# A change to a kernel

A Trainium2 kernel in raw Bass. Each change is traced through the code before it is run; then its result is given, and at the end why.

## The inputs

From the reference program:

~~~python
kernel_name = 'mk_metaformer_d4_conv_nchw256_r4_2789e0'
~~~

The reference program's inputs, by name, type and shape:

~~~text
x: float32 [4, 64, 16, 16]
L0_conv_W: float32 [64, 64]
L0_conv_b: float32 [64]
L0_ffn_Wr: float32 [64, 8]
L0_ffn_br: float32 [8]
L0_ffn_W1: float32 [8, 64, 128]
L0_ffn_b1: float32 [8, 128]
L0_ffn_W2: float32 [8, 128, 64]
L0_ffn_b2: float32 [8, 64]
L0_ffn_gamma: float32 [64]
L0_ffn_beta: float32 [64]
L1_conv_w1: float32 [64, 64, 1, 1]
L1_conv_b1: float32 [64]
L1_conv_w3: float32 [64, 64, 3, 3]
L1_conv_b3: float32 [64]
L1_conv_w5: float32 [64, 64, 5, 5]
L1_conv_b5: float32 [64]
L1_conv_wq: float32 [32, 64, 1, 1]
L1_conv_bq: float32 [32]
L1_conv_wk: float32 [32, 64, 1, 1]
L1_conv_bk: float32 [32]
L1_conv_wv: float32 [64, 64, 1, 1]
L1_conv_bv: float32 [64]
L1_conv_sigma: float32 []
L1_conv_ca_w1: float32 [4, 64, 1, 1]
L1_conv_ca_w2: float32 [64, 4, 1, 1]
L1_conv_sa_w: float32 [1, 2, 7, 7]
L1_conv_tail_w: float32 [64, 128, 1, 1]
L1_conv_tail_b: float32 [64]
L1_ffn_Wg: float32 [64, 8]
L1_ffn_bg: float32 [8]
L1_ffn_W1: float32 [8, 64, 256]
L1_ffn_b1: float32 [8, 256]
L1_ffn_W2: float32 [8, 256, 64]
L1_ffn_b2: float32 [8, 64]
L2_conv_conv_w: float32 [64, 256]
L2_conv_gamma: float32 [64]
L2_conv_beta: float32 [64]
L2_ffn_gate_w: float32 [64, 8]
L2_ffn_gate_b: float32 [8]
L2_ffn_W1: float32 [8, 64, 128]
L2_ffn_b1: float32 [8, 128]
L2_ffn_W2: float32 [8, 128, 64]
L2_ffn_b2: float32 [8, 64]
L3_conv_Wk: float32 [64, 64]
L3_conv_bk: float32 [64]
L3_conv_Wq: float32 [64, 64]
L3_conv_bq: float32 [64]
L3_conv_Wv: float32 [64, 64]
L3_conv_bv: float32 [64]
L3_conv_Wr: float32 [64, 64]
L3_conv_br: float32 [64]
L3_conv_w_dw: float32 [64, 2]
L3_ffn_gate_w: float32 [64, 8]
L3_ffn_gate_b: float32 [8]
L3_ffn_W1: float32 [8, 64, 128]
L3_ffn_b1: float32 [8, 128]
L3_ffn_W2: float32 [8, 128, 64]
L3_ffn_b2: float32 [8, 64]
~~~

## The kernel

This version passes the check below. Parts that the changes do not touch are left out, as marked.

~~~python
import math
import numpy as np
import concourse.bass as bass
from concourse import mybir
from contextlib import ExitStack
BATCH, CH, SIDE = 4, 64, 16
PIX = SIDE * SIDE
HALVES, INNER = 2, BATCH // 2
PART = HALVES * CH
COLS = INNER * PIX
TILES = COLS // 128
EXPERTS, TOP_K = 8, 2
HIDDEN = [128, 256, 128, 128]
PAD_SIDE = SIDE + 4
TAPS = 25
LEVELS = 3
LN_EPS = [1e-6, 1e-5, 1e-5, 1e-6, 1e-5, 1e-6, 1e-5, 1e-6, 1e-5]
def pack_plan():
    plan = {
        "first": [("center", 128), ("average", 128), ("eps6", 1), ("eps5", 1), ("minus_one", 1), ("pad", 1)],
        "l0": [("identity", 128), ("W", 128), ("b_row", 64), ("router", 16), ("router_b", 8), ("e_b1", 8),
               ("e_b2", 8), ("gamma", 1), ("beta", 1), ("rank", 64)],
# ... lines 23 to 39 left out
def metaformer(nc, a):
    F32, F16, BF16 = mybir.dt.float32, mybir.dt.float16, mybir.dt.bfloat16
    ALU, ACT, AX = mybir.AluOpType, mybir.ActivationFunctionType, mybir.AxisListType.X
    mm, tr = nc.tensor.matmul, nc.tensor.transpose
    act = nc.scalar.activation
    V, G = nc.vector, nc.gpsimd
    SPANS, WIDTHS = pack_plan()
    with ExitStack() as ctx:
        def sb(name, shape, dt=F32):
            return ctx.enter_context(nc.sbuf_tensor(name, shape, dt))
        def sem(name):
            return ctx.enter_context(nc.semaphore(name))
        both = [ctx.enter_context(nc.psum_tensor(f"banks{2 * i}{2 * i + 1}", [128, 1024], F32)) for i in range(2)]
        bank = [both[i // 2][:, (i % 2) * 512:(i % 2 + 1) * 512] for i in range(4)]
        bank += [ctx.enter_context(nc.psum_tensor(f"bank{i}", [128, 512], F32)) for i in range(4, 8)]
# ... lines 55 to 70 left out
        gauss = sb("gauss", [128, 2 * 2 * PIX])
        squares = sb("squares", [PART, COLS])
        log_var = sb("log_var", [PART, COLS])
        rstd = sb("rstd", [PART, COLS])
        normed = 3 * [sb(f"normed{k}", [PART, COLS]) for k in range(3)]
        x = [x_in] + (3 * [sb(f"x{k}", [PART, COLS]) for k in range(3)])[:8]
        split_x = [sb(f"split_x{h}", [128, COLS], F16) for h in range(HALVES)]
        padded = [sb(f"padded{h}", [128, INNER * PAD_SIDE * PAD_SIDE], F16) for h in range(HALVES)]
        hidden = [sb(f"hidden{i}", [128, 2 * COLS]) for i in range(3)]
        last_wide = sb("last_wide", [PART, COLS])
        term_odd = sb("term_odd", [PART, COLS])
        total_odd = sb("total_odd", [PART, COLS])
        term = [sb(f"term{i}", [PART, COLS]) for i in range(2)]
        total = sb("total", [PART, COLS])
        def P(p, name):
            o, w = SPANS[p][name]
            return pack[p][:, o:o + w]
        def chunk(t, j):
            return t[:, j * PIX:(j + 1) * PIX]
        def tile(t, i):
            return t[:, i * 128:(i + 1) * 128]
        names = """act_chain ao_ps att_exp att_in att_ps attn bn_ab bn_out bn_ps bn_rstd bn_stats bn_var borders_zero c_tok
            ca_cl ca_e ca_h ca_in ca_r ca_s cbam_done conv_done conv_loaded conv_out conv_split ctx_ps
            ctx_sb dist dve_chain e_key e_lev field_bias final_ps first_loaded gated_c gauss_loaded haar
            k_ps l0_exp l0_exp_in l0_loaded l0_mixed l0_q l0_relu l0_rn l0_rs2 l0_sim l0_simsq l0_t
            l0_t_rows l0_term l0_x1b l0_xn l1_loaded l2_loaded l3_loaded lap_ps lap_sb ln_centered ln_out
            ln_rstd ln_squared ln_variance mix_ps mix_w moe_gelu moe_hidden moe_term moe_total moe_wide
            moe_y moe_y_sb neg_scale nonlocal_in out_stored pool_chain pool_setup q_exp q_in q_ps q_sb qc_ps
            qc_sb qk_done qk_lin qk_sb qk_sq route_exp route_logits route_logits0 route_parts route_rows
            route_shift route_transposed sa_bc sa_cl sa_exp sa_in sa_map sa_ps small_loaded split_hi
            split_lo tail toeplitz_loaded tok_a tok_d tok_ps usum_ready v3_ps v3_rows v_hi v_lo v_rows
            v_rows_ps vtok vtok_ps w0_ps x_loaded x_ready z_ps w1_loaded0 w1_loaded1 w1_loaded2 w1_loaded3
            w2_loaded0 w2_loaded1 w2_loaded2 w2_loaded3 w1_split0 w1_split1 w1_split2 w1_split3""".split()
        S = {n: sem(n) for n in names}
        block = ctx.enter_context(nc.Block())
        @block.sync
        def _(sp):
            sp.dma_start(x_in[:, :], a["x"]).then_inc(S["x_loaded"], 16)
            sp.dma_start(pack["l0"][:, :], a["pack_l0"]).then_inc(S["l0_loaded"], 16)
            sp.dma_start(stage[0][:, :], a["w1_0"]).then_inc(S["w1_loaded0"], 16)
            sp.dma_start(w2[0][:, :], a["w2_0"]).then_inc(S["w2_loaded0"], 16)
            sp.dma_start(conv5[:, :], a["conv5"]).then_inc(S["conv_loaded"], 16)
            sp.dma_start(conv3[:, :], a["conv3"]).then_inc(S["conv_loaded"], 16)
            sp.dma_start(conv1[:, :], a["conv1"]).then_inc(S["conv_loaded"], 16)
            sp.dma_start(stage[1][:, :], a["w1_1"]).then_inc(S["w1_loaded1"], 16)
            sp.dma_start(w2[1][:, :], a["w2_1"]).then_inc(S["w2_loaded1"], 16)
            sp.dma_start(toeplitz[:, :], a["toeplitz"]).then_inc(S["toeplitz_loaded"], 16)
            sp.dma_start(pack["l2"][:, :], a["pack_l2"]).then_inc(S["l2_loaded"], 16)
            sp.dma_start(gauss[:, :], a["gauss"]).then_inc(S["gauss_loaded"], 16)
            for l in (2, 3):
                sp.dma_start(stage[l][:, :], a[f"w1_{l}"]).then_inc(S[f"w1_loaded{l}"], 16)
                sp.dma_start(w2[l][:, :], a[f"w2_{l}"]).then_inc(S[f"w2_loaded{l}"], 16)
            sp.dma_start(pack["l3"][:, :], a["pack_l3"]).then_inc(S["l3_loaded"], 16)
            for j in range(INNER):
                sp.wait_ge(S["x_ready"], 2 * 8 + j + 1 - 2)
                sp.dma_start(a["out"][:, j * PIX:(j + 1) * PIX], chunk(x[8], j)).then_inc(S["out_stored"], 16)
            sp.wait_ge(S["out_stored"], 32)
        mixer = [sb(f"mixer{i}", [128, COLS]) for i in range(6)]
        rs2, qnorm, lognorm, rnorm, unit, t_rows = mixer
# ... lines 130 to 146 left out
        neg_scale = sb("neg_scale", [128, 1])
        sig2 = sb("sig2", [128, 1])
        stats = sb("stats", [128, 4])
        R = [sb(f"R{h}", [96, COLS]) for h in range(2)]
        L = [sb(f"L{h}", [96, COLS]) for h in range(2)]
        simil, attn = relu_sim, sq_sim
        v_rows = sb("v_rows", [128, 8 * 65])
        ca_relu = sb("ca_relu", [8, 4])
        ca_in = sb("ca_in", [8, 2])
# ... lines 156 to 167 left out
        Z = sb("Z", [128, 8])
# ... lines 169 to 182 left out
        SETUP = 10
        NE = EXPERTS
        def grid(ap):
            return ap.rearrange("p (y x) -> p y x", x=SIDE)
        pads = [padded[h][:, :].rearrange("p (b y x) -> p b y x", b=INNER, y=PAD_SIDE) for h in range(2)]
        def spread_to(ap, n):
            g = ap.shape[1]
            return ap.unsqueeze(2).broadcast_to([ap.shape[0], g, n])
        def repeat(ap, n):
            return ap.unsqueeze(1).broadcast_to([ap.shape[0], n, ap.shape[1]])
        def g8(ap):
            return ap.rearrange("p (g e) -> p g e", e=8)
        class Steps:
            def __init__(self, eng, name):
                self.eng, self.sem, self.n = eng, S[name], 0
            def mark(self, ins):
                ins.then_inc(self.sem, 1)
                self.n += 1
                return self.n
            def link(self, ins):
                self.mark(ins)
                self.eng.wait_ge(self.sem, self.n)
        def x_count(k, j):
            return 2 * (k - 1) + j + 1
        fc_of = [h // 128 for h in HIDDEN]
        unit_base = [sum(NE * fc_of[i] for i in range(l)) for l in range(4)]
        LN_FFN = [1, 4, 6, 8]
        TRANSPOSE_AT = 4
        @block.tensor
        def _(pe):
            def norm(k, src, ready):
                for j in range(INNER):
                    ready(j)
                    mm(bank[4 + j][:, 0:PIX], P("first", "center"), chunk(src, j), start=True, stop=True)\
                        .then_inc(S["ln_centered"], 1)
                for j in range(INNER):
                    pe.wait_ge(S["ln_squared"], 2 * k + j + 1)
                    mm(bank[6 + j][:, 0:PIX], P("first", "average"), chunk(squares, j), start=True, stop=True)\
                        .then_inc(S["ln_variance"], 1)
            def x_ready(k):
                return lambda j: pe.wait_ge(S["x_ready"], x_count(k, j))
            def experts(l, k):
                fc, base = fc_of[l], unit_base[l]
                if l:
                    pe.wait_ge(S["ln_out"], 2 * k + 2)
                    pe.wait_ge(S[f"l{l}_loaded"], 16)
                    for i in range(TILES):
                        last = mm(bank[7][:, i * 16:(i + 1) * 16], tile(normed[k], i), P(f"l{l}", "router"),
                                  start=True, stop=True)
                    last.then_inc(S["route_logits"], 1)
                pe.wait_ge(S["split_lo"], 4 * (l + 1))
                pe.wait_ge(S["split_hi"], 4 * (l + 1))
                pe.wait_ge(S[f"w1_split{l}"], 2)
                pe.wait_ge(S[f"w2_loaded{l}"], 16)
                units = NE * fc
                def wide_at(e):
                    return max(TRANSPOSE_AT + 1 + e // 2, fc * (e - 1) + 1)
                def wide(e):
                    if e == 0:
                        pe.wait_ge(S["route_rows"], l)
                    if e >= 2:
                        pe.wait_ge(S["moe_term"], NE * (l - 1) + e - 1)
                    mm(bank[6 + e % 2][:, :], select[0:48, e * 128:(e + 1) * 128], rows[0:48, :],
                       start=True, stop=True).then_inc(S["moe_wide"], 1)
                def down(v):
                    e, f = divmod(v, fc)
                    pe.wait_ge(S["moe_gelu"], base + v + 1)
                    if f == 0 and e >= 2:
                        pe.wait_ge(S["moe_y_sb"], (NE - 1) * l + e - 1)
                    for h in range(HALVES):
                        last = mm(bank[4 + e % 2][64 * h:64 * h + 64, :],
                                  w2[l][:, (f * NE + e) * CH:(f * NE + e + 1) * CH],
                                  hidden[v % 3][:, h * 512:(h + 1) * 512], start=f == 0, stop=f == fc - 1)
                    last.then_inc(S["moe_y"], 1)
                for u in range(units):
                    e, f = divmod(u, fc)
                    if u >= 2:
                        pe.wait_ge(S["moe_gelu"], base + u - 1)
                    at = e * HIDDEN[l] + f * 128
                    for h in range(HALVES):
                        out = both[u % 2][:, h * 512:(h + 1) * 512]
                        mm(out, w1_hi[l][:, at:at + 128], split_x[h][:, :], start=True, stop=False)
                        last = mm(out, w1_lo[l][:, at:at + 128], split_x[h][:, :], start=False, stop=True)
                    last.then_inc(S["moe_hidden"], 1)
                    if u:
                        down(u - 1)
                    if l and u == TRANSPOSE_AT:
                        pe.wait_ge(S["route_parts"], l)
                        for i in range(TILES):
                            last = tr(bank[7][0:48, :].bitcast(BF16)[:, i * 128:(i + 1) * 128],
                                      parts[:, i * 48:(i + 1) * 48], ident16[:, :])
                        last.then_inc(S["route_transposed"], 1)
                    for e in range(NE if l else 0):
                        if wide_at(e) == u:
                            wide(e)
                for e in range(NE if l else 0):
                    if wide_at(e) >= units:
                        wide(e)
                down(units - 1)
            pe.wait_ge(S["first_loaded"], 16)
            norm(0, x[0], lambda j: pe.wait_ge(S["x_loaded"], 16))
            pe.wait_ge(S["l0_loaded"], 16)
            pe.wait_ge(S["ln_out"], 2)
            for i in range(TILES):
                last = mm(tile(bank[4], i), tile(normed[0], i), P("l0", "W"), start=True, stop=True)
            last.then_inc(S["l0_t"], 1)
            for j in range(INNER):
                pe.wait_ge(S["l0_xn"], j + 1)
                for h in range(HALVES):
                    for m in range(2):
                        at = j * PIX + m * 128
                        last = mm(bank[2 * j + h][:, m * PIX:(m + 1) * PIX], unit[64 * h:64 * h + 64, at:at + 128],
                                  chunk(unit, j)[64 * h:64 * h + 64, :], start=True, stop=True)
                    last.then_inc(S["l0_sim"], 1)
            pe.wait_ge(S["l0_t_rows"], 1)
            for j in range(INNER):
                pe.wait_ge(S["l0_simsq"], 2 * j + 2)
                for m in range(2):
                    for h in range(HALVES):
                        at = (2 * j + m) * 128 + 64 * h
                        last = mm(bank[5 + j][64 * h:64 * h + 64, 0:PIX], t_rows[:, at:at + 64],
                                  sq_sim[:, (2 * j + h) * 512 + m * PIX:(2 * j + h) * 512 + (m + 1) * PIX],
                                  start=m == 0, stop=m == 1)
                last.then_inc(S["l0_mixed"], 1)
            norm(1, x[1], x_ready(1))
            pe.wait_ge(S["usum_ready"], 2)
            for j in range(INNER):
                last = mm(bank[7][:, 16 * j:16 * j + 16], usum_wide[:, j * 128:(j + 1) * 128], P("l0", "router"),
                          start=True, stop=True)
            last.then_inc(S["route_logits0"], 1)
            experts(0, 1)
            norm(2, total, lambda j: pe.wait_ge(S["l0_term"], 16 + j + 1))
            norm(3, x[2], x_ready(2))
            pe.wait_ge(S["conv_split"], 2)
            pe.wait_ge(S["borders_zero"], 2)
            pe.wait_ge(S["v_hi"], 4)
            pe.wait_ge(S["v_lo"], 4)
            image = lambda ap: ap.rearrange("p (b y x) -> p b y x", b=INNER, x=SIDE)
            for t in range(TAPS):
                dy, dx = divmod(t, 5)
                for n, w in enumerate((conv_hi, conv_lo)):
                    for h in range(HALVES):
                        last = mm(image(bank[0][64 * h:64 * h + 64, :]), w[:, t * CH:(t + 1) * CH],
                                  pads[h][:, :, dy:dy + SIDE, dx:dx + SIDE],
                                  start=t == 0 and n == 0, stop=t == TAPS - 1 and n == 1)
            last.then_inc(S["conv_done"], 1)
            pe.wait_ge(S["l1_loaded"], 16)
            pe.wait_ge(S["conv_out"], 2)
            for h in range(HALVES):
                last = mm(bank[1][64 * h:64 * h + 64, :], P("l1", f"qk{h}"), O[:, :], start=True, stop=True)
            last.then_inc(S["qk_done"], 1)
            pe.wait_ge(S["ca_in"], 1)
            mm(bank[3][0:8, 0:4], P("l1", "ca1"), stats[:, :], start=True, stop=True).then_inc(S["ca_h"], 1)
            for i in range(TILES):
                last = mm(tile(bank[2], i), tile(O, i), P("l1", "wv"), start=True, stop=True)
            last.then_inc(S["v_rows_ps"], 1)
            pe.wait_ge(S["small_loaded"], 64)
            pe.wait_ge(S["ca_r"], 1)
            mm(bank[3][:, 0:2], ca2[0:8, :], ca_in[:, :], start=True, stop=True).then_inc(S["ca_s"], 1)
            def distances(j):
                for h in range(HALVES):
                    for m in range(2):
                        at = j * PIX + m * 128
                        last = mm(bank[4 + 2 * j + h][:, m * PIX:(m + 1) * PIX], L[h][0:96, at:at + 128],
                                  R[h][0:96, j * PIX:(j + 1) * PIX], start=True, stop=True)
                    last.then_inc(S["dist"], 1)
            pe.wait_ge(S["qk_lin"], 4)
            pe.wait_ge(S["qk_sq"], 4)
            pe.wait_ge(S["pool_setup"], SETUP)
            distances(0)
            pe.wait_ge(S["gated_c"], 2)
            for i in range(TILES):
                last = tr(tile(bank[3], i % 2 * 2 + i // 2), tile(gated, i), P("l0", "identity"))
            last.then_inc(S["c_tok"], 1)
            distances(1)
            pe.wait_ge(S["toeplitz_loaded"], 16)
            pe.wait_ge(S["v_rows"], 1)
            pe.wait_ge(S["sa_in"], 2)
            feats = sa_feat[:, :].rearrange("p (c b n h) -> p c n b h", c=2, b=INNER, n=2)
            for c in range(2):
                for n in range(2):
                    at = 8 * c + 4 * n
                    last = mm(bank[2][0:4, 0:PIX], sa_feat[:, at:at + 4], toeplitz[:, (2 * c + n) * PIX:(2 * c + n + 1) * PIX],
                              start=c + n == 0, stop=c + n == 2)
            last.then_inc(S["sa_ps"], 1)
            pe.wait_ge(S["qk_sb"], 1)
            for j in range(INNER):
                pe.wait_ge(S["attn"], 2 * j + 2)
                for r in range(4):
                    for m in range(2):
                        for h in range(HALVES):
                            i = 2 * j + h
                            at = i * 512 + m * PIX + r
                            last = mm(bank[j][64 * h:64 * h + 64, r * 65:(r + 1) * 65],
                                      attn[:, at:at + 4 * 63 + 1:4],
                                      v_rows[:, (2 * (2 * j + m) + h) * 65:(2 * (2 * j + m) + h + 1) * 65],
                                      start=m == 0, stop=m == 1)
                last.then_inc(S["ao_ps"], 1)
                if j == 0:
                    pe.wait_ge(S["sa_map"], 1)
                    for b in range(INNER):
                        last = mm(bank[3][:, b * PIX:(b + 1) * PIX], spread[0:4, b * 128:(b + 1) * 128],
                                  sa[:, 3 * PIX:4 * PIX], start=True, stop=True)
                    last.then_inc(S["sa_bc"], 1)
            pe.wait_ge(S["cbam_done"], 1)
            for j in range(INNER):
                mm(bank[2 + j][:, 0:PIX], P("l1", "tail0"), chunk(cbam, j), start=True, stop=False)
                pe.wait_ge(S["nonlocal_in"], j + 1)
                mm(bank[2 + j][:, 0:PIX], P("l1", "tail1"), chunk(nonlocal_, j), start=False, stop=True)\
                    .then_inc(S["tail"], 1)
            norm(4, x[3], x_ready(3))
            experts(1, 4)
            norm(5, x[4], x_ready(4))
            pe.wait_ge(S["l2_loaded"], 16)
            pe.wait_ge(S["ln_out"], 12)
            mm(bank[0][:, :], P("l2", "w0"), normed[5][:, :], start=True, stop=True).then_inc(S["w0_ps"], 1)
            pe.wait_ge(S["haar"], 3)
            for i in range(3):
                last = mm(bank[1][:, 0:128], P("l2", f"w{i + 1}"), detail[:, i * 128:(i + 1) * 128],
                          start=i == 0, stop=i == 2)
            last.then_inc(S["z_ps"], 1)
            pe.wait_ge(S["bn_stats"], 1)
            mm(bank[2][:, 0:2], P("l2", "pair_mean"), bn[:, 6:8], start=True, stop=True).then_inc(S["bn_ps"], 1)
            norm(6, x[5], x_ready(5))
            experts(2, 6)
            norm(7, x[6], x_ready(6))
            U = normed[7]
            pe.wait_ge(S["l3_loaded"], 16)
            pe.wait_ge(S["gauss_loaded"], 16)
            pe.wait_ge(S["ln_out"], 16)
            for i in range(TILES):
                last = tr(tile(bank[3], i), tile(U, i), P("l0", "identity"))
            last.then_inc(S["vtok_ps"], 1)
            mm(bank[0][:, :], P("l3", "wk"), U[:, :], start=True, stop=True).then_inc(S["k_ps"], 1)
            for i in range(TILES):
                last = mm(tile(bank[1], i), tile(U, i), P("l3", "wq"), start=True, stop=True)
            last.then_inc(S["q_ps"], 1)
            pe.wait_ge(S["vtok"], 1)
            for j in range(INNER):
                for n in range(2):
                    last = mm(bank[4 + j][:, :], tile(tok["v"], 2 * j + n), gauss[:, n * 512:(n + 1) * 512],
                              start=n == 0, stop=n == 1)
                last.then_inc(S["lap_ps"], 1)
            for i in range(TILES):
                last = mm(tile(bank[2], i), tile(U, i), P("l3", "wv"), start=True, stop=True)
            last.then_inc(S["v3_ps"], 1)
            def to_tokens(b, src, n):
                for i in range(TILES):
                    last = tr(tile(bank[b], i), tile(src, i), P("l0", "identity"))
                last.then_inc(S["tok_ps"], 1)
            pe.wait_ge(S["e_key"], 2)
            to_tokens(0, ekey, 1)
            pe.wait_ge(S["e_lev"], 2)
            to_tokens(6, elev[0], 2)
            pe.wait_ge(S["lap_sb"], 2)
            to_tokens(7, lap[0], 3)
            pe.wait_ge(S["v3_rows"], 1)
            to_tokens(2, lap[1], 4)
            pe.wait_ge(S["e_lev"], 6)
            to_tokens(3, elev[1], 5)
            to_tokens(4, elev[2], 6)
            pe.wait_ge(S["q_sb"], 1)
            for i in range(TILES):
                last = tr(tile(bank[1], i), tile(qtok[3], i), P("l0", "identity"))
            last.then_inc(S["qc_ps"], 1)
            pe.wait_ge(S["tok_a"], 2)
            for j in range(INNER):
                for n in range(2):
                    i = 2 * j + n
                    last = mm(bank[5][:, j * 128:(j + 1) * 128], tile(tok["value"], i), tile(tok["ek"], i),
                              start=n == 0, stop=n == 1)
            last.then_inc(S["ctx_ps"], 1)
            pe.wait_ge(S["tok_a"], 4)
            pe.wait_ge(S["tok_d"], 2)
            for j in range(INNER):
                for v, (en, ln) in enumerate((("e0", "v"), ("e1", "l1"), ("e2", "l2"))):
                    for n in range(2):
                        i = 2 * j + n
                        last = mm(bank[6 + j][:, v * 128:(v + 1) * 128], tile(tok[en], i), tile(tok[ln], i),
                                  start=n == 0, stop=n == 1)
                last.then_inc(S["att_ps"], 1)
            pe.wait_ge(S["ctx_sb"], 2)
            for j in range(INNER):
                last = mm(bank[0][:, j * 64:(j + 1) * 64], ctx_bd[:, j * 128:(j + 1) * 128], wr_scaled[:, :],
                          start=True, stop=True)
            last.then_inc(S["mix_ps"], 1)
            pe.wait_ge(S["qc_sb"], 1)
            for j in range(INNER):
                pe.wait_ge(S["mix_w"], 2 * j + 2)
                mm(bank[1 + j][:, 0:PIX], mix_bd[:, j * 128:(j + 1) * 128], chunk(query, j), start=True, stop=True)\
                    .then_inc(S["final_ps"], 1)
            norm(8, x[7], x_ready(7))
            experts(3, 8)
        @block.scalar
        def _(sc):
            sc.dma_start(pack["first"][:, :], a["pack_first"]).then_inc(S["first_loaded"], 16)
            nc.scalar.preload_act_table_set("natural_log_exp_and_others")
            st = Steps(sc, "act_chain")
            def norm(k):
                eps = P("first", "eps6" if LN_EPS[k] == 1e-6 else "eps5")
                for j in range(INNER):
                    sc.wait_ge(S["ln_centered"], 2 * k + j + 1)
                    act(chunk(squares, j), bank[4 + j][:, 0:PIX], ACT.Square).then_inc(S["ln_squared"], 1)
                marks = []
                for j in range(INNER):
                    sc.wait_ge(S["ln_variance"], 2 * k + j + 1)
                    marks.append(st.mark(act(chunk(log_var, j), bank[6 + j][:, 0:PIX], ACT.Ln, bias=eps)))
                for j in range(INNER):
                    sc.wait_ge(st.sem, marks[j])
                    act(chunk(rstd, j), chunk(log_var, j), ACT.Exp, scale=-0.5).then_inc(S["ln_rstd"], 1)
            def split(k, l):
                nc.scalar.preload_act_table_set("gelu_and_others")
                for j in range(INNER):
                    sc.wait_ge(S["ln_out"], 2 * k + j + 1)
                    for h in range(HALVES):
                        act(chunk(split_x[h], j)[64 * h:64 * h + 64, :], chunk(normed[k], j)[64 * h:64 * h + 64, :],
                            ACT.Copy).then_inc(S["split_hi"], 1)
            def tanh_half(out, in_):
                return act(out, in_, ACT.Tanh, scale=0.5)
            def experts(l, between):
                fc, base = fc_of[l], unit_base[l]
                for u in range(NE * fc):
                    e, f = divmod(u, fc)
                    sc.wait_ge(S["moe_hidden"], base + u + 1)
                    if u >= 3:
                        sc.wait_ge(S["moe_y"], base + u - 2)
                    act(hidden[u % 3][:, :], both[u % 2][:, :], ACT.Gelu,
                        bias=P(f"l{l}", "e_b1")[:, e * fc + f:e * fc + f + 1]).then_inc(S["moe_gelu"], 1)
                    between(u)
                    if u and u % fc == 0:
                        e = u // fc - 1
                        sc.wait_ge(S["moe_y"], base + u)
                        act(y_sb[e], bank[4 + e % 2][:, :], ACT.Identity, bias=P(f"l{l}", "e_b2")[:, e:e + 1])\
                            .then_inc(S["moe_y_sb"], 1)
                nc.scalar.preload_act_table_set("natural_log_exp_and_others")
            def route_exp(l):
                def step(u):
                    if u == 0:
                        sc.wait_ge(S["route_shift"], l)
                        tanh_half(rt["exp"][:, :], rt["shifted"][:, :]).then_inc(S["route_exp"], 1)
                return step
            sc.wait_ge(S["first_loaded"], 16)
            norm(0)
            for j in range(INNER):
                act(chunk(rs2, j), chunk(log_var, j), ACT.Exp, scale=-1.0).then_inc(S["l0_rs2"], 1)
            for j in range(INNER):
                sc.wait_ge(S["l0_q"], j + 1)
                st.link(act(chunk(lognorm, j), chunk(qnorm, j), ACT.Ln, scale=float(CH)))
                act(chunk(rnorm, j), chunk(lognorm, j), ACT.Exp, scale=-0.5).then_inc(S["l0_rn"], 1)
            for i in range(BATCH):
                sc.wait_ge(S["l0_sim"], i + 1)
                act(relu_sim[:, i * 512:(i + 1) * 512], bank[i][:, :], ACT.Relu).then_inc(S["l0_relu"], 1)
            norm(1)
            split(1, 0)
            def image_routing(u):
                if u < 3:
                    sc.wait_ge(S["l0_exp_in"], u + 1)
                    a_in, a_out = (("shifted", "prob"), ("shifted2", "prob2"), ("shifted3", "exp3"))[u]
                    tanh_half(l0[a_out][:, :], l0[a_in][:, :]).then_inc(S["l0_exp"], 1)
# ... lines 542 to 608 left out
        def _(ve):
            st = Steps(ve, "dve_chain")
            TT, TS, STT = V.tensor_tensor, V.tensor_scalar, V.scalar_tensor_tensor
            def rmax(out, in_):
                return V.tensor_reduce(out, in_, AX, ALU.max)
            def rsum(out, in_):
                return V.tensor_reduce(out, in_, AX, ALU.add)
            def norm(k):
                for j in range(INNER):
                    ve.wait_ge(S["ln_rstd"], 2 * k + j + 1)
                    TT(chunk(normed[k], j), bank[4 + j][:, 0:PIX], chunk(rstd, j), ALU.mult).then_inc(S["ln_out"], 1)
            def split(k, l):
                for j in range(INNER):
                    for h in range(HALVES):
                        ve.wait_ge(S["split_hi"], 4 * l + 2 * j + h + 1)
                        here, other = slice(64 * h, 64 * h + 64), slice(64 - 64 * h, 128 - 64 * h)
                        TT(chunk(split_x[h], j)[other, :], chunk(normed[k], j)[here, :], chunk(split_x[h], j)[here, :],
                           ALU.subtract).then_inc(S["split_lo"], 1)
            def top2(logit, groups, rank):
                st.link(rmax(rs_["peak"][:, 0:groups], g8(logit)))
# ... lines 629 to 642 left out
            def exp_of(t, n):
                st.link(TS(rt["rem"][:, 0:n], t, -1.0, 1.0, ALU.mult, ALU.add))
                st.link(V.reciprocal(rt["rem2"][:, 0:n], rt["rem"][:, 0:n]))
                st.link(STT(t, t, 1.0, rt["rem2"][:, 0:n], ALU.add, ALU.mult))
            def route(l):
                p = f"l{l}"
                ve.wait_ge(S["route_logits"], l)
                st.link(TT(g8(rt["logit"][:, :]), g8(bank[7][:, 0:64]), repeat(P(p, "router_b"), 8), ALU.add))
                st.link(rmax(rs_["peak"][:, :], g8(rt["logit"][:, :])))
                TT(g8(rt["shifted"][:, :]), g8(rt["logit"][:, :]), spread_to(rs_["peak"][:, :], 8), ALU.subtract)\
                    .then_inc(S["route_shift"], 1)
                ve.wait_ge(S["route_shift"], l)
                top2(rt["logit"][:, :], 8, P("l0", "rank"))
                ve.wait_ge(S["route_exp"], l)
                exp_of(rt["exp"][:, :], 64)
                st.link(TT(rt["picked"][:, :], rt["mask"][:, :], rt["exp"][:, :], ALU.mult))
# ... lines 659 to 664 left out
                st.link(V.tensor_copy(part[1], g8(rt["rem"][:, :])))
                TT(part[2], g8(rt["rem"][:, :]), part[1], ALU.subtract).then_inc(S["route_parts"], 1)
                ve.wait_ge(S["route_transposed"], l)
                V.tensor_copy(rows[:, :], bank[7][0:48, :].bitcast(BF16)[:, 0:COLS]).then_inc(S["route_rows"], 1)
            def experts(l):
                base, odd, k = unit_base[l] + NE * fc_of[l], total_odd, NE * (l - 1)
                for e in range(NE - 1):
                    w = bank[6 + e % 2]
                    ve.wait_ge(S["moe_wide"], k + e + 1)
                    ve.wait_ge(S["moe_y_sb"], (NE - 1) * l + e + 1)
                    if e % 2 == 0 and e >= 4:
                        ve.wait_ge(S["moe_total"], NE // 2 * (l - 1) + e // 2 - 1)
                    out = term[e // 2 % 2] if e % 2 == 0 else odd if e == 1 else term_odd
                    TT(out[:, :], y_sb[e], w[:, :], ALU.mult).then_inc(S["moe_term"], 1)
                    if e % 2 and e > 1:
                        ve.wait_ge(S["moe_term"], k + e + 1)
                        st.link(TT(odd[:, :], odd[:, :], term_odd[:, :], ALU.add))
                ve.wait_ge(S["moe_wide"], k + NE)
                V.tensor_copy(last_wide[:, :], bank[7][:, :]).then_inc(S["moe_term"], 1)
                ve.wait_ge(S["moe_total"], NE // 2 * l)
                st.link(TT(odd[:, :], odd[:, :], total[:, :], ALU.add))
                ve.wait_ge(S["moe_term"], k + NE)
                ve.wait_ge(S["moe_y"], base)
                for j in range(INNER):
                    st.link(STT(chunk(term_odd, j), chunk(bank[4 + (NE - 1) % 2], j),
                                P(f"l{l}", "e_b2")[:, NE - 1:NE], chunk(last_wide, j), ALU.add, ALU.mult))
                    TT(chunk(x[2 * l + 2], j), chunk(term_odd, j), chunk(odd, j), ALU.add).then_inc(S["x_ready"], 1)
            ve.wait_ge(S["w1_loaded0"], 16)
            V.tensor_copy(w1_hi[0][:, :], stage[0][:, :]).then_inc(S["w1_split0"], 1)
            ve.wait_ge(S["w1_split0"], 1)
            TT(w1_lo[0][:, :], stage[0][:, :], w1_hi[0][:, :], ALU.subtract).then_inc(S["w1_split0"], 1)
            norm(0)
            for j in range(INNER):
                ve.wait_ge(S["l0_rs2"], j + 1)
                STT(chunk(qnorm, j), bank[6 + j][:, 0:PIX], 1e-16 / CH * LN_EPS[0], chunk(rs2, j), ALU.max, ALU.mult)\
                    .then_inc(S["l0_q"], 1)
            ve.wait_ge(S["l0_loaded"], 16)
            ve.wait_ge(S["l0_t"], 1)
            TT(t_rows[:, :].rearrange("p (g c) -> p g c", c=64), bank[4][:, :].rearrange("p (g c) -> p g c", c=64),
               repeat(P("l0", "b_row"), 8), ALU.add).then_inc(S["l0_t_rows"], 1)
            for j in range(INNER):
                ve.wait_ge(S["l0_rn"], j + 1)
                ve.wait_ge(S["ln_out"], j + 1)
                TT(chunk(unit, j), chunk(normed[0], j), chunk(rnorm, j), ALU.mult).then_inc(S["l0_xn"], 1)
            for i in range(BATCH):
                ve.wait_ge(S["l0_relu"], i + 1)
                cut = slice(i * 512, (i + 1) * 512)
                TT(sq_sim[:, cut], relu_sim[:, cut], relu_sim[:, cut], ALU.mult).then_inc(S["l0_simsq"], 1)
            for j in range(INNER):
                ve.wait_ge(S["l0_mixed"], j + 1)
                TT(chunk(x[1], j), bank[5 + j][:, 0:PIX], chunk(x[0], j), ALU.add).then_inc(S["x_ready"], 1)
            for j in range(INNER):
                ve.wait_ge(S["ln_rstd"], 2 * 1 + j + 1)
                STT(chunk(normed[1], j), bank[4 + j][:, 0:PIX], 1.0, chunk(rstd, j), ALU.mult, ALU.mult,
                    accum_out=usum[:, j:j + 1]).then_inc(S["ln_out"], 1)
                ve.wait_ge(S["ln_out"], 2 * 1 + j + 1)
                V.tensor_copy(usum_wide[:, j * 128:(j + 1) * 128], usum[:, j:j + 1].broadcast_to([128, 128]))\
                    .then_inc(S["usum_ready"], 1)
            split(1, 0)
            ve.wait_ge(S["route_logits0"], 1)
            s4 = lambda name: l0_small[name][:, 0:4]
            c4 = lambda name: g8(l0[name][:, :])
            st.link(STT(c4("logit"), g8(bank[7][:, 0:32]), 1.0 / PIX, repeat(P("l0", "router_b"), 4), ALU.mult, ALU.add))
            st.link(rmax(s4("peak"), c4("logit")))
            TT(c4("shifted"), c4("logit"), spread_to(s4("peak"), 8), ALU.subtract).then_inc(S["l0_exp_in"], 1)
            ve.wait_ge(S["l0_exp"], 1)
            exp_of(l0["prob"][:, :], 32)
            st.link(rsum(s4("sum"), c4("prob")))
# ... lines 733 to 740 left out
            st.link(rmax(s4("peak2"), c4("scaled")))
            TT(c4("shifted2"), c4("scaled"), spread_to(s4("peak2"), 8), ALU.subtract).then_inc(S["l0_exp_in"], 1)
            ve.wait_ge(S["l0_exp"], 2)
            exp_of(l0["prob2"][:, :], 32)
            st.link(rsum(s4("sum2"), c4("prob2")))
            st.link(V.reciprocal(s4("inv2"), s4("sum2")))
            st.link(TT(c4("prob2"), c4("prob2"), spread_to(s4("inv2"), 8), ALU.mult))
            st.link(rmax(s4("peak3"), c4("prob2")))
            TT(c4("shifted3"), c4("prob2"), spread_to(s4("peak3"), 8), ALU.subtract).then_inc(S["l0_exp_in"], 1)
            top2(l0["prob2"][:, :], 4, P("l0", "rank"))
            ve.wait_ge(S["l0_exp"], 3)
            exp_of(l0["exp3"][:, :], 32)
            st.link(TT(l0["picked"][:, :], rt["mask"][:, 0:32], l0["exp3"][:, :], ALU.mult))
# ... lines 754 to 801 left out
                V.tensor_copy(R[h][0:32, :], QK[64 * h:64 * h + 32, :]).then_inc(S["qk_lin"], 1)
# ... lines 803 to 824 left out
            def normalise(j):
                ve.wait_ge(S["ao_ps"], j + 1)
                got = bank[j][:, 0:4 * 65].rearrange("p (r c) -> p r c", c=65)
                iz = inv_z[:, 4 * j:4 * j + 4]
                st.link(V.reciprocal(iz.unsqueeze(2), got[:, :, 64:65]))
                st.link(TT(chunk(ao_n, j).rearrange("p (r c) -> p r c", c=64), got[:, :, 0:64], spread_to(iz, 64),
                           ALU.mult))
                TT(chunk(nonlocal_, j), chunk(ao_n, j), chunk(O, j), ALU.add).then_inc(S["nonlocal_in"], 1)
# ... lines 833 to 934 left out
                V.tensor_copy(tok[name][:, :], bank[b][:, :]).then_inc(S["tok_d"], 1)
            ve.wait_ge(S["qc_ps"], 1)
            V.tensor_copy(query[:, :], bank[1][:, :]).then_inc(S["qc_sb"], 1)
# ... lines 938 to 941 left out
                V.tensor_copy(diag(ctx_bd, h), diag(bank[5], h)).then_inc(S["ctx_sb"], 1)
# ... lines 943 to 978 left out
        def _(po):
            po.dma_start(pack["l1"][:, :], a["pack_l1"]).then_inc(S["l1_loaded"], 16)
            po.dma_start(select[:, :], a["select"]).then_inc(S["small_loaded"], 16)
            po.dma_start(ident16[:, :], a["identity16"]).then_inc(S["small_loaded"], 16)
            po.dma_start(ca2[:, :], a["ca2"]).then_inc(S["small_loaded"], 16)
            po.dma_start(spread[:, :], a["spread"]).then_inc(S["small_loaded"], 16)
            setup = Steps(po, "pool_setup")
            for h in range(HALVES):
                G.memset(padded[h][:, :], 0.0).then_inc(S["borders_zero"], 1)
                po.wait_ge(S["borders_zero"], h + 1)
            for h in range(HALVES):
                setup.link(G.memset(R[h][64:96, :], 1.0))
                setup.link(G.memset(L[h][32:64, :], 1.0))
            setup.link(G.memset(v_rows[:, :].rearrange("p (g c) -> p g c", c=65)[:, :, 64:65], 1.0))
            setup.link(G.memset(ctx_bd[:, :], 0.0))
            setup.link(G.memset(mix_bd[:, :], 0.0))
            po.wait_ge(S["l1_loaded"], 16)
            G.tensor_tensor(sig2[:, :], P("l1", "cb1"), P("l1", "cb3"), ALU.add).then_inc(S["pool_chain"], 1)
            po.wait_ge(S["pool_chain"], 1)
            setup.link(G.tensor_tensor(conv_b[:, :], sig2[:, :], P("l1", "cb5"), ALU.add))
            po.wait_ge(S["conv_loaded"], 48)
            taps = conv5[:, :].rearrange("p (y x o) -> p y x o", y=5, x=5)
            t3 = conv3[:, :].rearrange("p (y x o) -> p y x o", y=3, x=3)
            for y in range(3):
                G.tensor_tensor(taps[:, 1 + y, 1:4, :], taps[:, 1 + y, 1:4, :], t3[:, y, :, :], ALU.add)\
                    .then_inc(S["pool_chain"], 1)
            po.wait_ge(S["pool_chain"], 4)
            G.tensor_tensor(taps[:, 2, 2, :], taps[:, 2, 2, :], conv1[:, :], ALU.add).then_inc(S["pool_chain"], 1)
            po.wait_ge(S["pool_chain"], 5)
            G.tensor_copy(conv_hi[:, :], conv5[:, :]).then_inc(S["conv_split"], 1)
            po.wait_ge(S["conv_split"], 1)
            G.tensor_tensor(conv_lo[:, :], conv5[:, :], conv_hi[:, :], ALU.subtract).then_inc(S["conv_split"], 1)
            po.wait_ge(S["l0_loaded"], 16)
            po.wait_ge(S["x_ready"], 2)
            G.tensor_scalar(x1_beta[:, :], x[1][:, :], P("l0", "beta"), None, ALU.add).then_inc(S["l0_x1b"], 1)
            def split_weights(l):
                po.wait_ge(S[f"w1_loaded{l}"], 16)
                G.tensor_copy(w1_hi[l][:, :], stage[l][:, :]).then_inc(S[f"w1_split{l}"], 1)
                po.wait_ge(S[f"w1_split{l}"], 1)
                G.tensor_tensor(w1_lo[l][:, :], stage[l][:, :], w1_hi[l][:, :], ALU.subtract)\
                    .then_inc(S[f"w1_split{l}"], 1)
            for l in (1, 2, 3):
                split_weights(l)
            po.wait_ge(S["l3_loaded"], 16)
            G.tensor_tensor(bias_out[:, :], P("l3", "br"), P("l3", "dw0"), ALU.mult).then_inc(S["pool_setup"], 1)
            G.tensor_tensor(wr_scaled[:, :], P("l3", "wr"), P("l3", "dw0_row"), ALU.mult).then_inc(S["pool_setup"], 1)
            def accumulate(l):
                before = NE // 2 * (l - 1)
                for n in range(NE // 2):
                    if n:
                        po.wait_ge(S["moe_total"], before + n)
                    po.wait_ge(S["moe_term"], NE * (l - 1) + 2 * n + 1)
                    G.tensor_tensor(total[:, :], (total if n else x[2 * l + 1])[:, :], term[n % 2][:, :], ALU.add)\
                        .then_inc(S["moe_total"], 1)
            for l in (1, 2, 3):
                accumulate(l)
def _stacked_rows(m):
    return np.concatenate([m, m], axis=0)
def _both_halves(m):
    r, c = m.shape
    out = np.zeros((2 * r, 2 * c), m.dtype)
    out[:r, :c] = m
    out[r:, c:] = m
    return out
def _column(v):
    return _stacked_rows(v.reshape(-1, 1))
def _row(v):
    return np.tile(v.reshape(1, -1), (128, 1))
# ... lines 1047 to 1065 left out
    both = np.concatenate([m.T for m in maps], axis=1).astype(np.float32)
    return both.reshape(2, 128, 2 * PIX).transpose(1, 0, 2).reshape(128, -1)
def kernel(**inputs):
# ... lines 1069 to 1075 left out
    halves = np.tile(np.eye(64, dtype=np.float32), (2, 2)) * np.float32(0.5)
# ... lines 1077 to 1079 left out
    vals["l0"] = {"identity": eye, "W": _both_halves(v["L0_conv_W"].T), "b_row": _row(v["L0_conv_b"]),
                  "router": _both_halves(v["L0_ffn_Wr"]), "router_b": _row(v["L0_ffn_br"]),
                  "gamma": _column(v["L0_ffn_gamma"]), "beta": _column(v["L0_ffn_beta"]),
                  "rank": _row(np.tile(np.arange(8, 0, -1), 8))}
    qk = np.concatenate([v["L1_conv_wq"][:, :, 0, 0], v["L1_conv_wk"][:, :, 0, 0]], axis=0).T
    none = np.zeros_like(qk)
    tail = v["L1_conv_tail_w"][:, :, 0, 0]
    vals["l1"] = {"cb1": _column(v["L1_conv_b1"]), "cb3": _column(v["L1_conv_b3"]),
                  "cb5": _column(v["L1_conv_b5"]), "sigma": np.tile(v["L1_conv_sigma"].reshape(1, 1), (128, 1)),
# ... lines 1089 to 1143 left out
    for name, arr in arrays.items():
        arr = np.ascontiguousarray(arr)
        sent[f"in_{name}"] = arr
        aps[name] = nc.dram_tensor(f"in_{name}", arr.shape, mybir.dt.from_np(arr.dtype), kind="ExternalInput").ap()
    aps["out"] = nc.dram_tensor("out_x", (128, 512), mybir.dt.float32, kind="ExternalOutput").ap()
# ... lines 1149 to 1152 left out
~~~

## The check

Each version is built for the chip and then run in the instruction-level simulator with its race detector on. The run must end, and the outputs must be finite and agree with the reference within bounds. A version can fail by a data race, a semaphore race, a deadlock, NaN or inf, wrong values, a read of memory that it has not written, or a refusal by the build. The simulator fills memory that was never written with NaN and refuses most reads of bytes that still belong to an earlier tile.

## Change 1, to the kernel above

~~~diff
--- before.py
+++ after.py
@@ -77,6 +77,7 @@
         split_x = [sb(f"split_x{h}", [128, COLS], F16) for h in range(HALVES)]
         padded = [sb(f"padded{h}", [128, INNER * PAD_SIDE * PAD_SIDE], F16) for h in range(HALVES)]
         hidden = [sb(f"hidden{i}", [128, 2 * COLS]) for i in range(3)]
+        idle_work = sb("idle_work", [128, 512], BF16)
         last_wide = sb("last_wide", [PART, COLS])
         term_odd = sb("term_odd", [PART, COLS])
         total_odd = sb("total_odd", [PART, COLS])
@@ -89,18 +90,19 @@
             return t[:, j * PIX:(j + 1) * PIX]
         def tile(t, i):
             return t[:, i * 128:(i + 1) * 128]
-        names = """act_chain ao_ps att_exp att_in att_ps attn bn_ab bn_out bn_ps bn_rstd bn_stats bn_var borders_zero c_tok
-            ca_cl ca_e ca_h ca_in ca_r ca_s cbam_done conv_done conv_loaded conv_out conv_split ctx_ps
-            ctx_sb dist dve_chain e_key e_lev field_bias final_ps first_loaded gated_c gauss_loaded haar
-            k_ps l0_exp l0_exp_in l0_loaded l0_mixed l0_q l0_relu l0_rn l0_rs2 l0_sim l0_simsq l0_t
-            l0_t_rows l0_term l0_x1b l0_xn l1_loaded l2_loaded l3_loaded lap_ps lap_sb ln_centered ln_out
-            ln_rstd ln_squared ln_variance mix_ps mix_w moe_gelu moe_hidden moe_term moe_total moe_wide
-            moe_y moe_y_sb neg_scale nonlocal_in out_stored pool_chain pool_setup q_exp q_in q_ps q_sb qc_ps
-            qc_sb qk_done qk_lin qk_sb qk_sq route_exp route_logits route_logits0 route_parts route_rows
-            route_shift route_transposed sa_bc sa_cl sa_exp sa_in sa_map sa_ps small_loaded split_hi
-            split_lo tail toeplitz_loaded tok_a tok_d tok_ps usum_ready v3_ps v3_rows v_hi v_lo v_rows
-            v_rows_ps vtok vtok_ps w0_ps x_loaded x_ready z_ps w1_loaded0 w1_loaded1 w1_loaded2 w1_loaded3
-            w2_loaded0 w2_loaded1 w2_loaded2 w2_loaded3 w1_split0 w1_split1 w1_split2 w1_split3""".split()
+        names = """act_chain ao_ps att_exp att_in att_ps attn bn_ab bn_out bn_ps bn_rstd bn_stats bn_var
+            borders_zero c_tok ca_cl ca_e ca_h ca_in ca_r ca_s cbam_done conv_done conv_loaded conv_out
+            conv_split ctx_ps ctx_sb dist dve_chain e_key e_lev field_bias final_ps first_loaded gated_c
+            gauss_loaded haar idle_work_zero k_ps l0_exp l0_exp_in l0_loaded l0_mixed l0_q l0_relu l0_rn
+            l0_rs2 l0_sim l0_simsq l0_t l0_t_rows l0_term l0_x1b l0_xn l1_loaded l2_loaded l3_loaded lap_ps
+            lap_sb ln_centered ln_out ln_rstd ln_squared ln_variance mix_ps mix_w moe_gelu moe_hidden
+            moe_term moe_total moe_wide moe_y moe_y_sb neg_scale nonlocal_in out_stored pool_chain
+            pool_setup q_exp q_in q_ps q_sb qc_ps qc_sb qk_done qk_lin qk_sb qk_sq route_exp route_logits
+            route_logits0 route_parts route_rows route_shift route_transposed sa_bc sa_cl sa_exp sa_in
+            sa_map sa_ps small_loaded split_hi split_lo tail toeplitz_loaded tok_a tok_d tok_ps usum_ready
+            v3_ps v3_rows v_hi v_lo v_rows v_rows_ps vtok vtok_ps w0_ps w1_loaded0 w1_loaded1 w1_loaded2
+            w1_loaded3 w1_split0 w1_split1 w1_split2 w1_split3 w2_loaded0 w2_loaded1 w2_loaded2 w2_loaded3
+            x_loaded x_ready z_ps""".split()
         S = {n: sem(n) for n in names}
         block = ctx.enter_context(nc.Block())
         @block.sync
@@ -208,17 +210,24 @@
         unit_base = [sum(NE * fc_of[i] for i in range(l)) for l in range(4)]
         LN_FFN = [1, 4, 6, 8]
         TRANSPOSE_AT = 4
+        NORM_TAIL = [8, 7, 0, 7, 7, 7, 7, 7, 7]
         @block.tensor
         def _(pe):
+            def busy(n, out):
+                cols = out.shape[-1]
+                for _ in range(n):
+                    mm(out, idle_work[:, 0:128], idle_work[:, 0:cols], start=True, stop=True)
             def norm(k, src, ready):
                 for j in range(INNER):
                     ready(j)
                     mm(bank[4 + j][:, 0:PIX], P("first", "center"), chunk(src, j), start=True, stop=True)\
                         .then_inc(S["ln_centered"], 1)
+                busy(1, bank[0][:, 0:PIX])
                 for j in range(INNER):
                     pe.wait_ge(S["ln_squared"], 2 * k + j + 1)
                     mm(bank[6 + j][:, 0:PIX], P("first", "average"), chunk(squares, j), start=True, stop=True)\
                         .then_inc(S["ln_variance"], 1)
+                busy(NORM_TAIL[k], bank[0][:, :])
             def x_ready(k):
                 return lambda j: pe.wait_ge(S["x_ready"], x_count(k, j))
             def experts(l, k):
@@ -230,6 +239,7 @@
                         last = mm(bank[7][:, i * 16:(i + 1) * 16], tile(normed[k], i), P(f"l{l}", "router"),
                                   start=True, stop=True)
                     last.then_inc(S["route_logits"], 1)
+                busy(6 if l else 3, bank[0][:, :])
                 pe.wait_ge(S["split_lo"], 4 * (l + 1))
                 pe.wait_ge(S["split_hi"], 4 * (l + 1))
                 pe.wait_ge(S[f"w1_split{l}"], 2)
@@ -279,6 +289,9 @@
                     if wide_at(e) >= units:
                         wide(e)
                 down(units - 1)
+                busy(10, bank[0][:, :])
+            pe.wait_ge(S["idle_work_zero"], 1)
+            busy(11, bank[0][:, :])
             pe.wait_ge(S["first_loaded"], 16)
             norm(0, x[0], lambda j: pe.wait_ge(S["x_loaded"], 16))
             pe.wait_ge(S["l0_loaded"], 16)
@@ -286,6 +299,7 @@
             for i in range(TILES):
                 last = mm(tile(bank[4], i), tile(normed[0], i), P("l0", "W"), start=True, stop=True)
             last.then_inc(S["l0_t"], 1)
+            busy(4, bank[0][:, :])
             for j in range(INNER):
                 pe.wait_ge(S["l0_xn"], j + 1)
                 for h in range(HALVES):
@@ -313,6 +327,7 @@
             experts(0, 1)
             norm(2, total, lambda j: pe.wait_ge(S["l0_term"], 16 + j + 1))
             norm(3, x[2], x_ready(2))
+            busy(8, bank[0][:, :])
             pe.wait_ge(S["conv_split"], 2)
             pe.wait_ge(S["borders_zero"], 2)
             pe.wait_ge(S["v_hi"], 4)
@@ -326,6 +341,7 @@
                                   pads[h][:, :, dy:dy + SIDE, dx:dx + SIDE],
                                   start=t == 0 and n == 0, stop=t == TAPS - 1 and n == 1)
             last.then_inc(S["conv_done"], 1)
+            busy(4, bank[1][:, :])
             pe.wait_ge(S["l1_loaded"], 16)
             pe.wait_ge(S["conv_out"], 2)
             for h in range(HALVES):
@@ -346,6 +362,7 @@
                         last = mm(bank[4 + 2 * j + h][:, m * PIX:(m + 1) * PIX], L[h][0:96, at:at + 128],
                                   R[h][0:96, j * PIX:(j + 1) * PIX], start=True, stop=True)
                     last.then_inc(S["dist"], 1)
+            busy(6, bank[4][:, :])
             pe.wait_ge(S["qk_lin"], 4)
             pe.wait_ge(S["qk_sq"], 4)
             pe.wait_ge(S["pool_setup"], SETUP)
@@ -379,6 +396,7 @@
                                       start=m == 0, stop=m == 1)
                 last.then_inc(S["ao_ps"], 1)
                 if j == 0:
+                    busy(6, bank[3][:, :])
                     pe.wait_ge(S["sa_map"], 1)
                     for b in range(INNER):
                         last = mm(bank[3][:, b * PIX:(b + 1) * PIX], spread[0:4, b * 128:(b + 1) * 128],
@@ -401,8 +419,10 @@
                 last = mm(bank[1][:, 0:128], P("l2", f"w{i + 1}"), detail[:, i * 128:(i + 1) * 128],
                           start=i == 0, stop=i == 2)
             last.then_inc(S["z_ps"], 1)
+            busy(18, bank[3][:, :])
             pe.wait_ge(S["bn_stats"], 1)
             mm(bank[2][:, 0:2], P("l2", "pair_mean"), bn[:, 6:8], start=True, stop=True).then_inc(S["bn_ps"], 1)
+            busy(14, bank[3][:, :])
             norm(6, x[5], x_ready(5))
             experts(2, 6)
             norm(7, x[6], x_ready(6))
@@ -441,6 +461,7 @@
             pe.wait_ge(S["e_lev"], 6)
             to_tokens(3, elev[1], 5)
             to_tokens(4, elev[2], 6)
+            busy(5, bank[5][:, :])
             pe.wait_ge(S["q_sb"], 1)
             for i in range(TILES):
                 last = tr(tile(bank[1], i), tile(qtok[3], i), P("l0", "identity"))
@@ -466,6 +487,7 @@
                 last = mm(bank[0][:, j * 64:(j + 1) * 64], ctx_bd[:, j * 128:(j + 1) * 128], wr_scaled[:, :],
                           start=True, stop=True)
             last.then_inc(S["mix_ps"], 1)
+            busy(24, bank[3][:, :])
             pe.wait_ge(S["qc_sb"], 1)
             for j in range(INNER):
                 pe.wait_ge(S["mix_w"], 2 * j + 2)
@@ -689,6 +711,7 @@
                     st.link(STT(chunk(term_odd, j), chunk(bank[4 + (NE - 1) % 2], j),
                                 P(f"l{l}", "e_b2")[:, NE - 1:NE], chunk(last_wide, j), ALU.add, ALU.mult))
                     TT(chunk(x[2 * l + 2], j), chunk(term_odd, j), chunk(odd, j), ALU.add).then_inc(S["x_ready"], 1)
+            V.memset(idle_work[:, :], 0.0).then_inc(S["idle_work_zero"], 1)
             ve.wait_ge(S["w1_loaded0"], 16)
             V.tensor_copy(w1_hi[0][:, :], stage[0][:, :]).then_inc(S["w1_split0"], 1)
             ve.wait_ge(S["w1_split0"], 1)
~~~

### Trace

1. The diff, hunk by hunk.
- A new SBUF tensor `idle_work`, [128, 512] BF16, 1 KiB per partition.
- `names` is re-flowed and gains `idle_work_zero`.
- `NORM_TAIL` and `busy(n, out)` are new. `busy` issues n matmuls of `idle_work` into `out`, with `start=True, stop=True` and no increment. `norm` gains one into `bank[0][:, 0:PIX]` and a tail into `bank[0]`.
- `experts` gains 3 or 6 before its split waits and 10 at its end, in `bank[0]`.
- The PE start gains a wait on `idle_work_zero` and 11 in `bank[0]`.
- After `l0_t`: 4 in `bank[0]`. After `norm(3)`: 8 in `bank[0]`. After `conv_done`: 4 in `bank[1]`.
- Before `distances(0)`: 6 in `bank[4]`. After the first `ao_ps`: 6 in `bank[3]`.
- Around `bn_ps`: 18 and 14 in `bank[3]`. After the token transposes: 5 in `bank[5]`. After `mix_ps`: 24 in `bank[3]`.
- The vector queue begins with a memset of `idle_work`.

2. Source data. Does anything read `idle_work` before it is written? `V.memset(idle_work[:, :], 0.0).then_inc(S["idle_work_zero"], 1)` is the only writer, and the PE waits for 1 ahead of its first `busy`. Every later `busy` is behind that wait on the same queue. The memset covers all 512 columns; `idle_work[:, 0:128]` and `idle_work[:, 0:cols]` lie inside. The semaphore has one increment and one wait.

3. Operand legality. Both operands are BF16 in SBUF: 128 stationary columns and 256 or 512 moving columns. The output is fp32 PSUM, one bank at most: 512 × 4 = 2048 bytes. `bank[0]` is the first 512-column slice of `both[0]`, so it does not cross a bank. The Trainium skill's PSUM page limits one matmul to one bank, and this is met.

4. Names. Comparing the old and new lists, all groups survive (`w1_split0..3`, `w2_loaded0..3`, `x_loaded`, `x_ready`, `z_ps`, `route_*`, `sa_*`, `tok_*`), with one addition. The list holds roughly 150 names, under the 256 on the core, of which some are reserved. SBUF grows by 1 KiB; the total cannot be formed because declarations are left out.

5. Accumulation. The PSUM page says `first_mm` clears the bits of the whole bank and quadrants. Does a `busy` land inside an open group? In `experts` both calls are outside the hi/lo pairs. In `norm` every product is a single closed matmul. After conv the group closed at `t == TAPS - 1 and n == 1`. In the ao loop each r-group closed at m == 1 before `ao_ps`, and the target is another bank. The `tail` pair has no `busy` between its halves. None is cut.

6. Stored results that a PE matmul could overwrite are the next concern: each target bank needs its prior reader finished, by a wait the PE has already passed.
- Start and `norm(0)`: `bank[0]` has no prior user. Busy(4) after `l0_t` is also ahead of the similarity products, which begin with `start=True`.
- `norm(1)`: the scalar Relu reads banks 0 to 3. The PE passed `l0_simsq` 2 and 4; square i follows `l0_relu` i+1, so all four reads ended.
- `experts(0)` has 8 units. Its end calls `down(7)`, which waits `moe_gelu >= base + 8`. All Gelu reads of both pairs are finished, so busy(10) in `bank[0]` is clear. With l=1, 16 units and base 8, the wait is 24: also the last. The same formula serves l=2 and 3.
- Mid-trip u=2 of l=0: the hidden matmul waits `moe_gelu >= base + 1`; no `busy` is in the loop.

7. `norm(2)`, `norm(3)` and busy(8) use `bank[0]`, with only `busy` products written there since `experts(0)`; banks 4 to 7 serve the norms. Then conv takes `bank[0]`. Does busy(4) into `bank[1]` meet the reader of conv? That reader uses `bank[0]`, a different bank, which the PSUM page permits. `bank[1]` was last read by Gelu, finished in step 6.

8. Busy(6) into `bank[4]` comes before the waits on `qk_lin`, `qk_sq` and `pool_setup`. The last reader there is the vector norm(3), which multiplies `bank[4 + j]` by `rstd`; the Square read is behind `ln_squared`. Is the multiply ordered before? The conv input needed `v_hi` 4 and `v_lo` 4, whose values are made from that normalised result. Their producing lines are left out, but the conv reads of `padded` already require it. The intervening products use banks 1, 2 and 3. Clear on the data dependence.

9. Busy(6) into `bank[3]` sits after the first `ao_ps` and before `pe.wait_ge(S["sa_map"], 1)`. `bank[3]` held the transposes of `gated`, counted by `c_tok`. Is their reader done without `sa_map`? The PE passed `pe.wait_ge(S["sa_in"], 2)` before multiplying by `sa_feat`. The features summarise these transposes over channels, so both feature blocks must be written by then, and their reads of `bank[3]` with them. The reducing lines are left out; no printed line shows a later reader. The `sa_bc` products then overwrite with `start=True`.

10. `norm(4)` now writes `bank[0]`, which held ao for j=0. `normalise` takes its reciprocal and product from the bank through `st.link` before the `nonlocal_in` increment, and the PE waited `nonlocal_in` 2 in the tail loop. Closed.

11. `norm(5)` follows `experts(1)`: `bank[0]` is free, then `w0` overwrites it. Busy(18) and busy(14) use `bank[3]`, last read by Gelu of unit 15 in `both[1]`, counted by `down(15)`. `bn_ps` uses `bank[2]`, so its reader is untouched.
`norm(6)` writes `bank[0]`, which holds the `w0` product. Before the first `busy` it has passed `x_ready` 9 and 10. `x[5]` is the result of this branch, so its last chunk needs the `w0` values. Its producing lines are left out; the dependence points to completed reads.

12. `norm(7)` follows `experts(2)`, clear as in step 6. In level 3, busy(5) into `bank[5]` meets the lap product of j=1. The PE waited `lap_sb` 2 and then transposed both `lap[0]` and `lap[1]`, whose second chunks come from `bank[5]`. Those transposes need the reads complete; the next writer is `ctx_ps`, behind it on the PE queue.

13. Busy(24) into `bank[3]`: it held `to_tokens(3, elev[1], 5)`. The att products read `tok["e1"]` after `tok_a` 4 and `tok_d` 2, six copies for six transposed sets, so that copy ended. The `mix_ps` reader uses `bank[0]`, not 3. `norm(8)` then writes `bank[0]`: `mix_w` reached 4 before the last final product, and `mix_bd` is built from those columns. Closed.

14. Deadlock: the only new wait is served by the first vector instruction, which has no wait of its own. No `busy` increments anything, so all counts stay the same.

15. No fault was found. The riskiest access is busy(6) into `bank[3]` ahead of `sa_map`, held by `pe.wait_ge(S["sa_in"], 2)`; next is `norm(6)` on `bank[0]`, held by `x_ready` 10. Both rest partly on unseen readers. The forecast is a pass, with a PSUM data race as the main remaining risk.

Verdict before the run: it passes the check (chance of passing: 88 in 100).

### Result

The version passed the check.

## Why change 1 passed

A near version failed with a data race:

~~~text
PsumBankConflict: PSUM bank conflict (core 0): Activation READ(bank7) and the earlier PE WRITE(bank7) both use PSUM bank 7, partitions 0-31, and nothing orders them: the earlier instruction is PE instruction #32 and engine Activation is only synchronized with PE instructions through #16.
Prior Instruction I-113 :  PE Matmult out=[dt.float32@bank7_set+256:[[512, 128], [1, 256]]] in=[dt.bfloat16@idle_work_set:[[512, 128], [1, 256]], dt.bfloat16@idle_work_set:[[512, 128], [1, 128]]] start_tensor_calc=True stop_tensor_calc=True tile_size=(128, 128) tile_position=(0, 0) 
[cut]
~~~

From that version to this one:

~~~diff
--- before.py
+++ after.py
@@ -211,5 +211,5 @@
         LN_FFN = [1, 4, 6, 8]
         TRANSPOSE_AT = 4
-        NORM_TAIL = [16, 14, 0, 14, 14, 14, 14, 14, 14]
+        NORM_TAIL = [8, 7, 0, 7, 7, 7, 7, 7, 7]
         @block.tensor
         def _(pe):
@@ -223,10 +223,10 @@
                     mm(bank[4 + j][:, 0:PIX], P("first", "center"), chunk(src, j), start=True, stop=True)\
                         .then_inc(S["ln_centered"], 1)
-                busy(1, bank[7][:, PIX:2 * PIX])
+                busy(1, bank[0][:, 0:PIX])
                 for j in range(INNER):
                     pe.wait_ge(S["ln_squared"], 2 * k + j + 1)
                     mm(bank[6 + j][:, 0:PIX], P("first", "average"), chunk(squares, j), start=True, stop=True)\
                         .then_inc(S["ln_variance"], 1)
-                busy(NORM_TAIL[k], bank[7][:, PIX:2 * PIX])
+                busy(NORM_TAIL[k], bank[0][:, :])
             def x_ready(k):
                 return lambda j: pe.wait_ge(S["x_ready"], x_count(k, j))
~~~

In `norm`, the tail `busy` is queued right after the two averaging matmuls into `bank[6 + j]`. The scalar queue then reads those banks with `ACT.Ln`, after a wait on `ln_variance`. `busy` increments nothing, so that wait orders the read only after the averages. What keeps this safe is the target in `busy(NORM_TAIL[k], bank[0][:, :])`: the PE writes bank 0 while Ln reads banks 6 and 7.

The near version aimed the tail at `bank[7][:, PIX:2 * PIX]`. Its message names a PE write at `bank7_set+256` and an Activation read of bank 7, with synchronization only through PE #16. Counting matmuls, the 11 starting products, two centres, one busy and two averages make 16; #32 is the sixteenth matmul after. By that count the reader is the `ACT.Ln` of j = 1 in `norm(0)`, whose wait for `ln_variance` 2 reaches only the second average, #16. Disjoint columns did not help, because the message judges by bank and partitions; the Trainium skill's PSUM page states the same rule.

Moving to bank 0 creates a second duty: its earlier readers must have ended. Before `norm(4)`, `pe.wait_ge(S["nonlocal_in"], j + 1)` reaches 2. After each `experts`, `down(units - 1)` has waited for the last Gelu. Before `norm(6)`, `x_ready` 10 depends on unprinted lines.

On a chip. No chip run of this version is shown, and a pass in the simulator leaves that open.

The trace in hindsight. The forecast was right. Step 7 comes nearest to the deciding fact, noting that "banks 4 to 7 serve the norms" while the filler uses `bank[0]`; steps 6 and 10 close earlier bank 0 readers. No step names the `ACT.Ln` read of banks 6 and 7 overlapping the tail, and step 15 ranks `bank[3]` as riskiest instead.

Step 4's "roughly 150" is false: the new list has 134 names, still under the 256 on the core, of which some are reserved. Steps 8, 9, 11, 12 and 13 rested partly on left-out readers; the pass shows that the simulator's detector found no conflict there.

To carry over. When filler matmuls without an increment are queued after a signalled PSUM result, check that their bank is not the one the waiting engine is about to read, even at other columns, and that the chosen bank's earlier readers are already waited for.
